# A change to a kernel

A Trainium2 kernel in raw Bass. Each change is traced through the code before it is run; then its result is given, and at the end why.

## The inputs

From the reference program:

~~~python
kernel_name = 'mk_flamingo_gated_d4_seqx_r8_b0d937'
~~~

The reference program's inputs, by name, type and shape:

~~~text
x: float32 [4, 256, 256]
ctx_1024: float32 [4, 256, 128]
g_xattn: float32 [4]
g_ffn: float32 [4]
L0_xattn_in_proj_w: float32 [256, 128]
L0_xattn_conv_w: float32 [256, 4]
L0_xattn_conv_b: float32 [256]
L0_xattn_x_proj_w: float32 [40, 256]
L0_xattn_dt_proj_w: float32 [256, 8]
L0_xattn_dt_proj_b: float32 [256]
L0_xattn_A_log: float32 [256, 16]
L0_xattn_D: float32 [256]
L0_ffn_w_gate: float32 [1024, 256]
L0_ffn_w_up: float32 [1024, 256]
L0_ffn_w_down: float32 [256, 1024]
L1_xattn_Wq: float32 [256, 2048]
L1_xattn_Wk: float32 [128, 2048]
L1_xattn_Wv: float32 [128, 2048]
L1_xattn_Wo: float32 [2048, 256]
L1_xattn_gq: float32 [128]
L1_xattn_gk: float32 [128]
L1_ffn_gate_w: float32 [16, 256]
L1_ffn_expert_gate_up: float32 [16, 352, 256]
L1_ffn_expert_down: float32 [16, 256, 176]
L1_ffn_shared_gate_up: float32 [1408, 256]
L1_ffn_shared_down: float32 [256, 704]
L1_ffn_shared_gate_vec: float32 [1, 256]
L2_xattn_Wq: float32 [128, 128]
L2_xattn_bq: float32 [128]
L2_xattn_Wk: float32 [128, 128]
L2_xattn_bk: float32 [128]
L2_ffn_W1: float32 [1024, 256]
L2_ffn_W2: float32 [256, 1024]
L2_ffn_W3: float32 [1024, 256]
L3_xattn_Wq: float32 [128, 128]
L3_xattn_bq: float32 [128]
L3_xattn_Wk: float32 [128, 128]
L3_xattn_bk: float32 [128]
L3_ffn_gate_weight: float32 [8, 256]
L3_ffn_gate_up_weights: float32 [8, 352, 256]
L3_ffn_down_weights: float32 [8, 256, 176]
L3_ffn_shared_gate_up: float32 [704, 256]
L3_ffn_shared_down: float32 [256, 352]
~~~

## The kernel

This version passes the check below. Parts that the changes do not touch are left out, as marked.

~~~python
def flamingo_kernel(nc, dram, out):
    import concourse.bass as bass
    from concourse import mybir
    from contextlib import ExitStack
    f32, bf16, f32r = mybir.dt.float32, mybir.dt.bfloat16, mybir.dt.float32r
    ALU, ACT = mybir.AluOpType, mybir.ActivationFunctionType
    AX = mybir.AxisListType.X
    P = 128
    DM, TOK, HALF = 256, 1024, 512
    NT, TH = TOK // P, HALF // P
    KC = DM // P
    NS = 16
    HEADS = 16
    HEADS2 = 2 * HEADS
    I0, I2 = 1024, 1024
    E1, F1, TOP1 = 16, 176, 4
    E3, F3, TOP3 = 8, 176, 2
    I1, I3 = 20 * F1, 10 * F3
    NJ = {1: -(-I1 // P), 2: I2 // P, 3: -(-I3 // P)}
    GU, WJ = 2 * KC * P, 2 * KC * P + DM
    J1A = 22
    MAGIC = 1.5 * 2.0 ** 23
    EPS = 1e-5
    SCALE = float(P) ** -0.5
    at = {"fixed": -(-nc.sbuf_base // 64) * 64}
    limit = nc.sbuf_usable_end
    def place(region, name, shape, dt=f32):
        size = 2 if dt == bf16 else 4
        for n in shape[1:]:
            size *= n
        size = -(-size // 64) * 64
        t = nc.alloc_sbuf_tensor_at(name, shape, dt, offset=at[region])
        at[region] += size
        assert at[region] <= limit, (name, at[region], limit)
        return t
# ... lines 36 to 46 left out
    ident = place("fixed", "ident_f", [P, P])
# ... lines 48 to 70 left out
    wvo = place("A1", "a1_wvo", [P, HEADS, DM])
# ... lines 72 to 74 left out
    aw = [place(f"AW{l}", f"am_w{n}{l}", [P, P]) for l in (2, 3) for n in "qk"]
    at["B"] = max(at["A1"], at["A2"])
    at["B0"] = at["B1"] = at["B3"] = at["B"]
    sel = {1: place("B1", "sel1", [96, NJ[1], P], bf16)}
    fr = {1: place("B1", "f1_router", [P, KC, 32])}
    f1a = place("B1", "f1_wa", [P, J1A, WJ])
    at["B1a"] = at["B1"]
    f1b = place("B1", "f1_wb", [P, NJ[1] - J1A, WJ])
    f3w = place("B3", "f3_w", [P, NJ[3], WJ])
    sel[3] = place("B3", "sel3", [96, NJ[3], P], bf16)
    fr[3] = place("B3", "f3_router", [P, KC, 32])
    w0raw = place("B0", "w0_raw", [P, 3, KC * I0])
    at["Bp"] = at["Bm"] = at["Bf"] = at["B0"]
    xpad0 = place("Bm", "m_xpad0", [P, 2, 2, DM + 3])
    u = [place("Bm", f"m_u{h}", [P, 2, HALF]) for h in range(2)]
    dlt = [place("Bm", f"m_delta{h}", [P, 2, HALF]) for h in range(2)]
    du0 = place("Bm", "m_du0", [P, 2, HALF])
    dA = [place("Bm", f"m_dA{i}", [P, 2, HALF]) for i in range(2)]
    dBu = [place("Bm", f"m_dBu{i}", [P, 2, HALF]) for i in range(2)]
    Bs = [place("Bm", f"m_Bs{i}", [P, HALF]) for i in range(3)]
    hst0 = place("Bm", "m_h", [P, 2, HALF])
    hC = [place("Bm", f"m_hC{i}", [P, 2, HALF]) for i in range(2)]
    bcs = [place("Bm", f"m_bc_split{h}", [96, HALF], bf16) for h in range(2)]
    zinv = place("Bm", "m_inv1", [P, 2, HALF])
    hst = [hst0, zinv]
    dts = zinv[0:8, 0, :]
    m_in = place("Bm", "m_in_w", [P, DM])
    m_bc = place("Bm", "m_bc_w", [P, 2, 96])
    m_dt = place("Bm", "m_dt_w", [P, 2, 8])
    m_dtw = place("Bm", "m_dtw", [8, DM])
    xq = [place("Bf", f"q_x{h}", [P, TH, DM], bf16) for h in range(2)]
    xqa = place("Bf", "q_xa", [P, TH, DM])
    xqT = [place("Bf", f"q_xT{h}", [P, KC, HALF], bf16) for h in range(2)]
    sg0 = [place("Bf", f"q_sg{i}", [P, I0]) for i in range(2)]
    h0 = [place("Bf", f"q_h{i}", [P, I0]) for i in range(2)]
    h0a = [place("Bf", f"q_ha{i}", [P, I0]) for i in range(2)]
    hq = place("Bf", "q_hq", [P, I0], bf16)
# ... lines 112 to 117 left out
    sel_bc = place("W0", "sel_bc", [96, 2 * NS, P], bf16)
# ... lines 119 to 122 left out
    PT = place("W1", "a_PT", [P, 2, HALF])
# ... lines 124 to 134 left out
    AQ = KC * P + P
# ... lines 136 to 158 left out
    SOFTPLUS = [(dA[0][:, :, :], dBu[0][:, :, :], hC[0][:, :, :], dA[1][:, :, :]),
                (hst0[:, :, :], dBu[1][:, :, :], hC[1][:, :, :], zinv[:, :, :])]
    BC_PARTS = [[Bs[h][0:96, 256 * p:256 * (p + 1)].bitcast(bf16) for p in range(2)] for h in range(2)]
    c_gate, c_cw, c_cb, c_dtb, c_al, c_D, c_gq, c_gk, c_b = 0, 8, 16, 18, 20, 52, 54, 55, 56
    stack = ExitStack()
    ps = stack.enter_context(nc.psum_tensor("psum", [P, 8, 512], f32))
    psb = ps[:, :, :].bitcast(bf16)
    sems = {}
    def S(name):
        if name not in sems:
            sems[name] = stack.enter_context(nc.semaphore(name))
        return sems[name]
    LOADS = [
# ... lines 172 to 185 left out
    ORDER = ["M", "F0", "A1", "F"]
    POOL_STEPS = [k for k, s in enumerate(ORDER) if s in ("M", "A1")]
    def begin(eng, k):
        if k:
            eng.wait_ge(S("pe_step"), k)
            eng.wait_ge(S("act_step"), k)
            eng.wait_ge(S("dve_step"), k)
            done = sum(1 for s in POOL_STEPS if s < k)
            if done:
                eng.wait_ge(S("pool_step"), done)
    def loaded(eng, *names):
        for n in names:
            group, count = load_count[n]
            eng.wait_ge(S("ld_" + group), count)
    def chain(eng, sem):
        n = [0]
        def link(ins):
            n[0] += 1
            ins.then_inc(S(sem), 1)
            eng.wait_ge(S(sem), n[0])
        return link
    def bc(ap, shape):
        return ap.to_broadcast(shape)
    gate_col = {"M": 0, "F0": 4, "A1": 1, "F1": 5, "A2": 2, "F2": 6, "A3": 3, "F3": 7}
# ... lines 210 to 215 left out
    FT = [(l, h, 2 * (l - 1) + h, j) for l in (1, 2, 3) for h in range(2) for j in range(NJ[l])]
    FN = len(FT)
    FIRST = [G0[l] + h * NJ[l] for l in (1, 2, 3) for h in range(2)] + [FN]
    ROUTED = [2 * NJ[1] if 2 * NJ[1] <= g < G0[3] else g if g < 2 * NJ[1] else g - 2 * NJ[2] for g in range(FN + 1)]
    beside = {}
    def put(place_, *what):
        beside.setdefault(place_, []).append(what)
    def put_norm(p, l, h, d=1):
        put(p, "stats", (f"F{l}", h))
        put(p + d, "normalise", (f"F{l}", h))
        put(p + 2 * d + 1, "xT", l, h, 0)
        put(p + 3 * d + 1, "xT", l, h, 1)
        if l != 2:
            put(p + 4 * d + 1, "logits", l, h)
            put(p + 5 * d + 1, "route", l, h)
            put(p + 7 * d + 1, "cmbT", l, h)
    def put_attention(p, l, h, d=1):
        put(p - 1, "residual", l - 1, h)
        put(p, "stats", (f"A{l}", h))
        put(p + 2 * d, "normalise", (f"A{l}", h))
        put(p + 3 * d, "aT", l, h, 0)
        put(p + 4 * d, "aT", l, h, 1)
        put(p + 5 * d, "apply", l, h, 0)
        put(p + 6 * d, "apply", l, h, 1)
        put_norm(p + 6 * d, l, h, d)
    def put_map(p, l):
        for s_ in range(14):
            put(p, "map", l, s_)
            if 2 <= s_ % 7 < 6:
                put(p + 1, "map_norm", l, s_)
                p += 2
            p += 2
# ... lines 248 to 252 left out
    for s_ in range(4):
        put(2 * FIRST[1] - 3 + 2 * s_, "mix", 2 * s_)
    put(2 * FIRST[1] + 6, "butterfly", 2)
    put(2 * FIRST[1] + 10, "butterfly", 4)
    put_attention(2 * FIRST[1] + 3, 2, 0, 4)
    put_map(2 * FIRST[1] + 12, 3)
    put_attention(2 * FIRST[2] + 3, 2, 1)
    put_attention(2 * FIRST[3] + 3, 3, 0)
    put(2 * FIRST[3] + 2, "router_w", 3)
    put_attention(2 * FIRST[4] + 3, 3, 1, 2)
    put(2 * FIRST[5] + 3, "residual", 3, 0)
    bank7 = [w for p in sorted(beside) for w in beside[p] if w[0] in ("xT", "logits", "cmbT", "map", "mix", "aT", "apply")]
    VALUE_AT = [2 * v for v in range(HEADS // 2)] + [NS + 6 + v for v in range(HEADS // 2)]
    def raw_w(l, j):
        if l == 1:
            return f1a[:, j, :] if j < J1A else f1b[:, j - J1A, :]
        return (f2w if l == 2 else f3w)[:, j, :]
    block = stack.enter_context(nc.Block())
    @block.sync
    def _(sp):
        reached = 0
        for name, dst, step, group in LOADS:
            if step > reached:
                if step == 4:
                    sp.wait_ge(S("f_wg"), G0[2])
                    sp.wait_ge(S("f_wd"), G0[2])
                    sp.wait_ge(S("f_cw"), G0[2])
                elif step == 0.5:
                    sp.wait_ge(S("wvo_copied"), HEADS // 2)
                else:
                    begin(sp, step)
# ... lines 284 to 291 left out
    def _(pe):
        mm = nc.tensor.matmul
        def transpose_norm(h, s, banks=(2, 3)):
            pe.wait_ge(S("ln_done"), ln_index[s])
            for c in range(KC):
                for t in range(TH):
                    last = nc.tensor.transpose(ps[:, banks[c], t * P:(t + 1) * P], xn[h][:, t, c * P:(c + 1) * P], ident[:, :])
            last.then_inc(S("xT_psum"), 1)
        def mm3(out, wh, wl, xh, xl, start, stop, **kw):
            mm(out, wh, xh, start=start, stop=False, **kw)
            mm(out, wh, xl, start=False, stop=False, **kw)
            return mm(out, wl, xh, start=False, stop=stop, **kw)
        def ssm(k):
# ... lines 305 to 324 left out
            def broadcast_B(g):
                if g:
                    pe.wait_ge(S("m_Bcopy"), g)
                mm(ps[:, 2, :], sel_bc[:, g % NS, :], bcs[g // NS][:, :], start=True, stop=True).then_inc(S("m_B"), 1)
            def output(h):
                pe.wait_ge(S("m_yz"), h + 1)
                for t in range(TH):
                    b, lb = t // 2, t % 2
                    for e in range(2):
                        last = nc.tensor.transpose(ps[:, 4 + t // 2, (t % 2) * DM + e * P:(t % 2) * DM + (e + 1) * P],
                                                   u[h][:, e, b * DM + lb * P:b * DM + (lb + 1) * P], ident[:, :])
                return last
            loaded(pe, "wvT0", "wo0")
            broadcast_B(0)
            broadcast_B(1)
            broadcast_B(2)
            for g in range(2 * NS + 1):
                if g:
                    pe.wait_ge(S("m_hC"), g)
                if g < 2 * NS:
                    mm(ps[:, 3, :], sel_bc[:, NS + g % NS, :], bcs[g // NS][:, :], start=True, stop=True).then_inc(S("m_C"), 1)
                if g + 3 < 2 * NS:
                    broadcast_B(g + 3)
                if g:
                    if g == NS + 1:
                        pe.wait_ge(S("m_y_read"), 1)
                    for e in range(2):
                        last = mm(ps[:, e, :], ident[:, :], hC[(g - 1) % 2][:, e, :], start=(g - 1) % NS == 0, stop=(g - 1) % NS == NS - 1)
                    last.then_inc(S("m_y"), 1)
                if g in VALUE_AT:
                    v = VALUE_AT.index(g)
                    if v == HEADS // 2:
                        loaded(pe, "wvT1", "wo1")
                        pe.wait_ge(S("m_res"), 1)
                    if v >= 2:
                        pe.wait_ge(S("wvo_copied"), v - 1)
                    if v == 3:
                        pe.wait_ge(S("w_scales"), 1)
                    mm(ps[:, 4 + v % 2, 0:DM], wvT[:, v % (HEADS // 2), :], wo[:, v % (HEADS // 2), :], start=True, stop=True).then_inc(S("wvo_psum"), 1)
                if g == 5:
                    pe.wait_ge(S("wvo_copied"), 2)
                    pe.wait_ge(S("wabs_part"), 1)
                    pe.wait_ge(S("ones_set"), 1)
                    mm(ps[:, 5, 256:259], ones[:, :], wabs[:, 0:3], start=True, stop=True).then_inc(S("wabs_sum"), 1)
                if g == NS + 2:
                    pe.wait_ge(S("wvo_copied"), HEADS // 2)
                    output(0).then_inc(S("m_out"), 1)
            pe.wait_ge(S("wvo_copied"), HEADS)
            output(1).then_inc(S("pe_step"), 1)
        def ffn0(k):
            def inputs(h):
                pe.wait_ge(S("q_xq"), h + 1)
                for c in range(KC):
                    for t in range(TH):
                        last = nc.tensor.transpose(psb[:, 2, c * HALF + t * P:c * HALF + (t + 1) * P],
                                                   xq[h][:, t, c * P:(c + 1) * P], identb[:, :])
                last.then_inc(S("q_xTp"), 1)
            def gate_up(t):
# ... lines 383 to 385 left out
                for n in range(2):
                    for w, b0, free in ((0, 3, "q_sg"), (1, 5, "q_h")):
# ... lines 388 to 391 left out
                        for c in range(KC):
                            last = mm(ps[:, b0 + n, :], xqT[h][:, c, (t % TH) * P:(t % TH + 1) * P],
                                      w0q[w][:, c * I0 + n * 512:c * I0 + (n + 1) * 512], start=c == 0, stop=c == KC - 1)
                        last.then_inc(S("q_gate" if w == 0 else "q_up"), 1)
            def down(t):
                pe.wait_ge(S("q_hT"), t + 1)
                if t >= 2:
                    pe.wait_ge(S("q_out"), t - 1)
                if t == 0:
                    pe.wait_ge(S("w0_ready"), 3)
                for j in range(I0 // P):
                    last = mm(ps[:, t % 2, 0:DM], hqT[:, j, :], w0q[2][:, j * DM:(j + 1) * DM], start=j == 0, stop=j == I0 // P - 1)
                last.then_inc(S("q_down"), 1)
            def hidden_T(t):
                pe.wait_ge(S("q_hq"), t + 1)
                if t:
                    pe.wait_ge(S("q_hT"), t)
                for j in range(I0 // P):
                    last = nc.tensor.transpose(psb[:, 7, j * P:(j + 1) * P], hq[:, j * P:(j + 1) * P], identb[:, :])
                last.then_inc(S("q_hTp"), 1)
# ... lines 412 to 448 left out
            def norm_transpose(i):
                pe.wait_ge(S("a_qsq"), i + 1)
                pe.wait_ge(S("a_ql"), i + 1)
                for t in range(TH):
                    last = mm(ps[:, 6, t:t + 1], qsq[:, t * P:(t + 1) * P], ones[:, 0:1], start=True, stop=True)
                last.then_inc(S("a_qn"), 1)
                pe.wait_ge(S("a_ktok"), i + 1)
                for t in range(TH):
                    last = nc.tensor.transpose(ps[:, 7, t * P:(t + 1) * P], ktok[:, t * P:(t + 1) * P], ident[:, :])
                last.then_inc(S("a_kt"), 1)
# ... lines 459 to 513 left out
        def use_bank7(w):
            n = bank7.index(w)
            if n:
                pe.wait_ge(S("b7_free"), n)
# ... lines 518 to 575 left out
        def ffns(k):
# ... lines 577 to 593 left out
            def combine(g):
                l, h, q, j = FT[g]
                if l == 2:
                    return
                if j == 0:
                    pe.wait_ge(S("b7_free"), bank7.index(("cmbT", l, h)) + 1)
                    loaded(pe, f"sel{l}")
                if ROUTED[g]:
                    pe.wait_ge(S("f_h"), ROUTED[g])
                mm(ps[:, 6, :], sel[l][:, j, :], cmbT[h][:, :], start=True, stop=True).then_inc(S("f_cw"), 1)
            def down(g):
                l, h, q, j = FT[g]
                if j == 0 and q:
                    pe.wait_ge(S("x_added"), q)
                pe.wait_ge(S("f_wd"), g + 1)
                pe.wait_ge(S("f_hl"), g + 1)
                for t in range(TH):
                    sl = slice(t * P, (t + 1) * P)
                    last = mm3(ps[:, t // 2, (t % 2) * DM:(t % 2 + 1) * DM], hh[g % 2][:, sl], hl[g % 2][:, sl],
                               wdh[g % 3][:, :], wdl[g % 3][:, :], j == 0 and t % 2 == 0, j == NJ[l] - 1, skip_group_check=True)
                last.then_inc(S("f_down"), 1)
# ... lines 615 to 637 left out
    def _(act):
        A = nc.scalar.activation
        link = chain(act, "act_chain")
        def copy(out_, in_):
            return A(out_, in_, ACT.Copy)
        def parts(i):
            if i >= 2:
                act.wait_ge(S("a_q"), i - 1)
                act.wait_ge(S("a_w"), i - 1)
            copy(awh[i % 2][:, 0:KC * P].rearrange("p (c n) -> p c n", c=KC), wq[:, :, (i % HEADS) * P:(i % HEADS + 1) * P])
            copy(awh[i % 2][:, KC * P:AQ], wk[:, (i % HEADS) * P:(i % HEADS + 1) * P]).then_inc(S("a_wh"), 1)
        def norm_T(n, banks, dst):
            act.wait_ge(S("xT_psum"), n)
            for c in range(KC):
                last = copy(dst[:, c, :], ps[:, banks[c], :])
            last.then_inc(S("xT_hi"), 1)
        def ssm(k):
# ... lines 655 to 669 left out
            def sum_weights(i):
                loaded(act, "w0raw")
                return A(w_values[:, :], w0raw[:, i, :], ACT.Abs, accum_out=wabs[:, i:i + 1])
            for h in range(2):
                act.wait_ge(S("m_dbl"), h + 1)
                if h:
                    act.wait_ge(S("m_dpre"), h)
                copy(dts[:, :], ps[0:8, 3 + 4 * h, :]).then_inc(S("m_dts"), 1)
                copy(BC_PARTS[h][0], ps[0:96, 2 + 4 * h, :]).then_inc(S("m_p1"), 1)
                if h:
                    for i in range(2):
# ... lines 681 to 694 left out
                y, w, lnw, inv = SOFTPLUS[h]
                act.wait_ge(S("m_w"), h + 1)
                A(lnw, w, ACT.Ln).then_inc(S("m_ln"), 1)
            for h in range(2):
                y, w, lnw, inv = SOFTPLUS[h]
                act.wait_ge(S("m_ln"), h + 1)
                A(inv, lnw, ACT.Exp, scale=-1.0).then_inc(S("m_lnw"), 1)
            def copy_B(g):
                act.wait_ge(S("m_B"), g + 1)
                if g >= 3:
                    act.wait_ge(S("m_dBu"), g - 2)
                copy(Bs[g % 3][:, :], ps[:, 2, :]).then_inc(S("m_Bcopy"), 1)
            act.wait_ge(S("m_bcs"), 2)
            copy_B(0)
            copy_B(1)
            link(sum_weights(1))
            sum_weights(2).then_inc(S("wabs_part"), 1)
            for g in range(2 * NS):
                h, n = g // NS, g % NS
                if n == 0:
                    act.wait_ge(S("m_du"), h + 1)
                for e in range(2):
                    if g:
                        act.wait_ge(S("m_h"), 2 * (g - 1) + e + 1)
                    A(ps[:, 6 + e, :].rearrange("p (b l) -> p b l", b=2)[:, :, 1:DM],
                      dlt[h][:, e, :].rearrange("p (b l) -> p b l", b=2)[:, :, 1:DM],
                      ACT.Exp, scale=negA[:, e, n:n + 1]).then_inc(S("m_dA"), 1)
                    if e == 0 and g + 2 < 2 * NS:
                        copy_B(g + 2)
                if g - 2 in VALUE_AT:
                    v = VALUE_AT.index(g - 2)
                    act.wait_ge(S("wvo_psum"), v + 1)
                    copy(wvo[:, v, :], ps[:, 4 + v % 2, 0:DM]).then_inc(S("wvo_copied"), 1)
            act.wait_ge(S("w_scales"), 1)
            for i in range(3):
                link(A(w0raw[:, i, :], w0raw[:, i, :], ACT.Identity, scale=winv[:, i:i + 1], bias=magic[:, :]))
                A(w0raw[:, i, :], w0raw[:, i, :], ACT.Identity, bias=nmagic[:, :]).then_inc(S("w0_round"), 1)
            copy(scratch[:, 0:8], tg[:, :]).then_inc(S("act_step"), 1)
        def ffn0(k):
            def inputs(h):
                act.wait_ge(S("q_xTp"), h + 1)
                copy(xqT[h][:, :, :].rearrange("p c t -> p (c t)"), psb[:, 2, :]).then_inc(S("q_xT"), 1)
            inputs(0)
            for t in range(NT + 2):
                if t < NT:
                    if t % TH == 0:
# ... lines 741 to 749 left out
                if t == NT - 2:
                    copy(ch[:, :], ctxT[:, :]).then_inc(S("a_ch"), 1)
                    loaded(act, "wq", "wk")
                    parts(0)
# ... lines 754 to 761 left out
                if t >= 2:
                    act.wait_ge(S("q_hTp"), t - 1)
                    if t >= 3:
                        act.wait_ge(S("q_down"), t - 2)
                    copy(hqT[:, :, :].rearrange("p j t -> p (j t)"), psb[:, 7, :]).then_inc(S("q_hT"), 1)
            copy(scratch[:, 0:8], tg[:, :]).then_inc(S("act_step"), 1)
        def attn1(k):
            def value_parts(i):
                if i >= 2:
                    act.wait_ge(S("a_out"), i - 1)
                copy(voh[i % 2][:, :], wvo[:, i % HEADS, :]).then_inc(S("a_voh"), 1)
            def squares(i):
                act.wait_ge(S("a_k"), i + 1)
                if i:
                    act.wait_ge(S("a_qn"), i)
                A(ksq[:, :], ps[:, 7, :], ACT.Square).then_inc(S("a_ksq"), 1)
                act.wait_ge(S("a_q"), i + 1)
                act.wait_ge(S("a_rks"), i + 1)
                A(qsq[:, :], ps[:, 6, :], ACT.Square).then_inc(S("a_qsq"), 1)
                if i > 1:
                    act.wait_ge(S("a_s"), i - 1)
                copy(qh[i % 2][:, :], ps[:, 6, :]).then_inc(S("a_qh"), 1)
            def keys_hi(i):
                act.wait_ge(S("a_kt"), i + 1)
                act.wait_ge(S("gqk_ready"), 1)
                A(kh[:, :], ps[:, 7, :], ACT.Copy, scale=gqk[:, :]).then_inc(S("a_kh"), 1)
            def ac_hi(i):
                act.wait_ge(S("a_ac"), i + 1)
                if i:
                    act.wait_ge(S("a_out"), i)
                copy(ah[:, :], ps[:, 4, :]).then_inc(S("a_ah"), 1)
            norm_T(1, (6, 7), xTh)
            squares(0)
            keys_hi(0)
            for i in range(HEADS2 + 1):
# ... lines 797 to 806 left out
                if i:
                    act.wait_ge(S("a_pt"), i)
                    if i > 1:
                        act.wait_ge(S("a_ac"), i - 1)
                    copy(PT[:, :, :], ps[:, 4:6, :]).then_inc(S("a_pts"), 1)
                if i + 1 < HEADS2:
                    keys_hi(i + 1)
# ... lines 814 to 824 left out
            ac_hi(HEADS2 - 1)
            copy(scratch[:, 0:8], tg[:, :]).then_inc(S("act_step"), 1)
        def bank7_put(w):
            act.wait_ge(S("b7_put"), bank7.index(w) + 1)
        def side(place_):
            for w in beside.get(place_, ()):
                kind = w[0]
                if kind == "xT":
                    _, l, h, c = w
                    bank7_put(w)
                    copy(xTp[h][0][:, c, :], ps[:, 7, :]).then_inc(S("f_xT_hi"), 1)
                elif kind == "aT":
                    bank7_put(w)
                    copy(xnT[:, w[3], :], ps[:, 7, :]).then_inc(S("b7_free"), 1)
                elif kind == "route":
                    _, l, h = w
# ... lines 841 to 859 left out
            def gu_hi(g):
                l, h, q, j = FT[g]
                if j == 0:
                    loaded(act, {1: "f1a", 2: "f2w", 3: "f3w"}[l])
                if l == 1 and j == J1A:
                    loaded(act, "f1b")
                if g >= 2:
                    act.wait_ge(S("f_gu"), g - 1)
                copy(wgh[g % 2][:, :], raw_w(l, j)[:, 0:GU]).then_inc(S("f_wgh"), 1)
            def d_hi(g):
                l, h, q, j = FT[g]
                if l == 2 and j == 0:
                    act.wait_ge(S("w2_mixed"), 2)
                if g >= 3:
                    act.wait_ge(S("f_down"), g - 2)
                copy(wdh[g % 3][:, :], raw_w(l, j)[:, GU:WJ]).then_inc(S("f_wdh"), 1)
            def rows_hi(g):
                if FT[g][0] == 2:
                    act.wait_ge(S("f_m"), g + 1)
                else:
                    act.wait_ge(S("f_h"), ROUTED[g] + 1)
                if g >= 2:
                    act.wait_ge(S("f_down"), g - 1)
                copy(hh[g % 2][:, :], sg[g % 2][:, :]).then_inc(S("f_hh"), 1)
# ... lines 884 to 917 left out
    def _(dve):
        V = nc.vector
        link = chain(dve, "dve_chain")
        n_tail = [0]
        def stats(h):
            n_tail[0] += 1
            for t in range(TH):
                last = V.bn_stats(bst[:, t, :], x[:, h * TH + t, :])
            link(last)
            for t in range(TH):
                last = V.bn_aggr(mv[:, t, :], bst[:, t, :])
            link(last)
            V.tensor_scalar(ve[:, :], mv[:, :, 1], EPS, None, ALU.add).then_inc(S("ln_var"), 1)
        def normalise(h, dst):
            dve.wait_ge(S("ln_rstd"), n_tail[0])
            for t in range(TH):
                last = V.tensor_scalar(dst[:, t, :], x[:, h * TH + t, :], mv[:, t, 0:1], rstd[:, t:t + 1],
                                       ALU.subtract, ALU.mult)
            last.then_inc(S("ln_done"), 1)
        def tail(h):
            stats(h)
            normalise(h, xn[h])
        def residual(s, h, bank=0):
            xv = x[:, h * TH:(h + 1) * TH, :].rearrange("p t d -> p (t d)")
            c = gate_col[s]
            link(V.scalar_tensor_tensor(xv, ps[:, bank:bank + 2, :].rearrange("p a n -> p (a n)"), tg[:, c:c + 1], xv, ALU.mult, ALU.add))
        def x_lo(n, banks, hi, lo):
            dve.wait_ge(S("xT_hi"), n)
            for c in range(KC):
                last = V.tensor_tensor(lo[:, c, :], ps[:, banks[c], :], hi[:, c, :].bitcast(f32), ALU.subtract)
            last.then_inc(S("xT_ready"), 1)
        def quantise_weights():
            dve.wait_ge(S("wabs_sum"), 1)
            link(V.tensor_scalar(wscale[:, :], ps[:, 5, 256:259], 1.0 / (DM * I0), EPS, ALU.mult, ALU.add))
            V.reciprocal(winv[:, :], wscale[:, :]).then_inc(S("w_scales"), 1)
            dve.wait_ge(S("w_scales"), 1)
        def quantise(i):
            dve.wait_ge(S("w0_round"), i + 1)
            V.tensor_scalar(w0q[i][:, :], w0raw[:, i, :], 1.0, -1.0, ALU.min, ALU.max).then_inc(S("w0_ready"), 1)
            dve.wait_ge(S("w0_ready"), i + 1)
        def ssm(k):
# ... lines 959 to 968 left out
            for h in range(2):
                dve.wait_ge(S("m_xcopy"), h + 1)
                other = (dA[0], dA[1])[h]
                for e in range(2):
                    for c in range(4):
# ... lines 974 to 981 left out
                        else:
                            V.scalar_tensor_tensor(dst, src, w, prev, ALU.mult, ALU.add).then_inc(S("m_conv"), 1)
            loaded(dve, "x")
            tail(0)
            for h in range(2):
# ... lines 987 to 993 left out
                V.tensor_copy(bcs[h][32:64, :], p2[32:64, :])
                V.tensor_copy(bcs[h][64:96, :], r2[64:96, :]).then_inc(S("m_bcs"), 1)
                dve.wait_ge(S("m_bcs"), h + 1)
                if h == 0:
                    tail(1)
            for h in range(2):
                y, w, lnw, inv = SOFTPLUS[h]
                dve.wait_ge(S("m_ex"), h + 1)
                V.tensor_scalar(w, y, 1.0, None, ALU.add).then_inc(S("m_w"), 1)
                dve.wait_ge(S("m_w"), h + 1)
                link(V.scalar_tensor_tensor(du[h][:, :, :], w, 1.0, y, ALU.subtract, ALU.subtract))
# ... lines 1005 to 1008 left out
            def delta(h):
                y, w, lnw, inv = SOFTPLUS[h]
                dve.wait_ge(S("m_lnw"), h + 1)
                link(V.tensor_tensor(du[h][:, :, :], du[h][:, :, :], inv, ALU.mult))
                link(V.tensor_tensor(dlt[h][:, :, :], dlt[h][:, :, :], du[h][:, :, :], ALU.subtract))
                if h == 0:
                    for e in range(2):
                        V.memset(ps[:, 6 + e, :].rearrange("p (b l) -> p b l", b=2)[:, :, 0:1], 0.0)
                V.tensor_tensor(du[h][:, :, :], dlt[h][:, :, :], u[h][:, :, :], ALU.mult).then_inc(S("m_du"), 1)
            delta(0)
            delta(1)
            def gated(h):
                dve.wait_ge(S("m_y"), (h + 1) * NS)
                for e in range(2):
                    last = V.scalar_tensor_tensor(dlt[h][:, e, :], u[h][:, e, :], small[:, c_D + e:c_D + e + 1], ps[:, e, :], ALU.mult, ALU.add)
                last.then_inc(S("m_y_read"), 1)
                dve.wait_ge(S("m_y_read"), h + 1)
                dve.wait_ge(S("m_z"), h + 1)
                for e in range(2):
                    last = V.tensor_tensor(u[h][:, e, :].rearrange("p (b l) -> p b l", b=2), dlt[h][:, e, :].rearrange("p (b l) -> p b l", b=2),
                                           xn[h][:, :, :].rearrange("p (b e) l -> p e b l", e=2)[:, e], ALU.mult)
                last.then_inc(S("m_yz"), 1)
            for g in range(2 * NS + 1):
                if g < 2 * NS:
                    dve.wait_ge(S("m_dBu"), g + 1)
                    if g >= 2:
                        dve.wait_ge(S("m_hC"), g - 1)
                    for e in range(2):
                        dve.wait_ge(S("m_dA"), 2 * g + e + 1)
                        V.tensor_tensor_scan(hst[g % 2][:, e, :], ps[:, 6 + e, :], dBu[g % 2][:, e, :], 0.0, ALU.mult, ALU.add).then_inc(S("m_h"), 1)
                if g:
                    dve.wait_ge(S("m_h"), 2 * g)
                    dve.wait_ge(S("m_C"), g)
                    if g >= 3:
                        dve.wait_ge(S("m_y"), g - 2)
                    V.tensor_tensor(hC[(g - 1) % 2][:, :, :], hst[(g - 1) % 2][:, :, :], bc(ps[:, 3, :].unsqueeze(1), [P, 2, HALF]),
                                    ALU.mult).then_inc(S("m_hC"), 1)
                if g == 6:
                    quantise_weights()
                if g == NS + 1:
                    gated(0)
                if g == NS + 4:
                    dve.wait_ge(S("m_out"), 1)
                    residual("M", 0, 4)
                    V.tensor_copy(scratch[:, 12:13], epsc[:, :]).then_inc(S("m_res"), 1)
                if g == NS + 5:
                    stats(0)
                if g == NS + 8:
                    normalise(0, xn[0])
            gated(1)
            quantise(0)
            dve.wait_ge(S("pe_step"), k + 1)
            residual("M", 1, 4)
            V.tensor_copy(scratch[:, 8:9], epsc[:, :]).then_inc(S("dve_step"), 1)
        def ffn0(k):
            def quantise_x(h):
                q = qs[h]
                am_, s_, r_, su = q[:, 4:8], q[:, 8:12], q[:, 12:16], q[:, 16:20]
                link(V.tensor_reduce(am_, xn[h][:, :, :], AX, ALU.max, apply_absolute_value=True))
                link(V.tensor_scalar(s_, am_, 1.0 / 127.0, EPS, ALU.mult, ALU.add))
# ... lines 1069 to 1077 left out
            def output(t):
                dve.wait_ge(S("q_down"), t + 1)
                V.scalar_tensor_tensor(x[:, t, :], ps[:, t % 2, 0:DM], qs[t // TH][:, 20 + t % TH:21 + t % TH], x[:, t, :],
                                       ALU.mult, ALU.add).then_inc(S("q_out"), 1)
            def within_8_bits(t):
                dve.wait_ge(S("q_r"), t + 1)
                if t:
                    dve.wait_ge(S("q_hTp"), t)
                V.tensor_scalar(hq[:, :], h0a[t % 2][:, :], 127.0, -128.0, ALU.min, ALU.max).then_inc(S("q_hq"), 1)
# ... lines 1087 to 1125 left out
        def attn1(k):
            x_lo(1, (6, 7), xTh, xTl)
            stats(1)
            def key_norms(i):
                dve.wait_ge(S("a_ksq"), i + 1)
                if i:
                    dve.wait_ge(S("a_rk"), i)
                V.tensor_reduce(rks[:, :], ksq[:, :].rearrange("p (t d) -> p t d", t=TH), AX, ALU.add).then_inc(S("a_rks"), 1)
            def queries_lo(i):
                dve.wait_ge(S("a_qh"), i + 1)
                V.tensor_tensor(ql[i % 2][:, :], ps[:, 6, :], qh[i % 2][:, :].bitcast(f32), ALU.subtract).then_inc(S("a_ql"), 1)
            def keys_scaled(i):
                dve.wait_ge(S("a_rk"), i + 1)
                if i:
                    dve.wait_ge(S("a_kt"), i)
                V.tensor_tensor(ktok[:, :].rearrange("p (t d) -> p t d", t=TH), ps[:, 7, :].rearrange("p (t d) -> p t d", t=TH),
                                bc(rk[:, :].unsqueeze(2), [P, TH, P]), ALU.mult).then_inc(S("a_ktok"), 1)
            def query_norms(i):
                dve.wait_ge(S("a_qn"), i + 1)
                if i:
                    dve.wait_ge(S("a_rq"), i)
                V.tensor_copy(rqs[:, :], ps[:, 6, 0:TH]).then_inc(S("a_rqs"), 1)
            def keys_lo(i):
                dve.wait_ge(S("a_kh"), i + 1)
                V.scalar_tensor_tensor(kl[:, :], ps[:, 7, :], gqk[:, :], kh[:, :].bitcast(f32), ALU.mult, ALU.subtract).then_inc(S("a_kT"), 1)
            def ac_lo(i):
                dve.wait_ge(S("a_ah"), i + 1)
                V.tensor_tensor(al[:, :], ps[:, 4, :], ah[:, :].bitcast(f32), ALU.subtract).then_inc(S("a_al"), 1)
# ... lines 1154 to 1195 left out
        def take_logits(l, h):
            e = E1 if l == 1 else E3
            nl = e + 1 if l == 1 else e
            V.tensor_copy(rl[:, :, 0:nl], ps[:, 7, 0:TH * 32].rearrange("p (t n) -> p t n", t=TH)[:, :, 0:nl]).then_inc(S("b7_free"), 1)
            dve.wait_ge(S("b7_free"), bank7.index(("logits", l, h)) + 1)
            V.memset(rp[:, :, e:24], -1.0)
            link(V.tensor_reduce(rc[:, 0, :], rl[:, :, 0:e], AX, ALU.max))
            V.tensor_tensor(rw[:, :, 0:e], rl[:, :, 0:e], bc(rc[:, 0, :].unsqueeze(2), [P, TH, e]), ALU.subtract).then_inc(S("f_shift"), 1)
# ... lines 1204 to 1231 left out
        def bank7_put(w):
            dve.wait_ge(S("b7_put"), bank7.index(w) + 1)
# ... lines 1234 to 1309 left out
            def weighted(g):
                dve.wait_ge(S("f_m"), g + 1)
                dve.wait_ge(S("f_cw"), ROUTED[g] + 1)
                V.tensor_tensor(sg[g % 2][:, :], sg[g % 2][:, :], ps[:, 6, :], ALU.mult).then_inc(S("f_h"), 1)
# ... lines 1314 to 1347 left out
    def _(pool):
        G = nc.gpsimd
        n_rstd = [0]
        def rstd_of():
            n_rstd[0] += 1
            pool.wait_ge(S("ln_var"), n_rstd[0])
            G.tensor_tensor(rstd[:, :], ve[:, :], mhalf[:, :], ALU.pow).then_inc(S("ln_rstd"), 1)
        def parts(i):
            pool.wait_ge(S("a_wh"), i + 1)
            G.tensor_tensor(awl[i % 2][:, 0:KC * P].rearrange("p (c n) -> p c n", c=KC), wq[:, :, (i % HEADS) * P:(i % HEADS + 1) * P],
                            awh[i % 2][:, 0:KC * P].bitcast(f32).rearrange("p (c n) -> p c n", c=KC), ALU.subtract)
            G.tensor_tensor(awl[i % 2][:, KC * P:AQ], wk[:, (i % HEADS) * P:(i % HEADS + 1) * P], awh[i % 2][:, KC * P:AQ].bitcast(f32),
                            ALU.subtract).then_inc(S("a_w"), 1)
        def context_lo():
            pool.wait_ge(S("a_ch"), 1)
            G.tensor_tensor(cl[:, :], ctxT[:, :], ch[:, :].bitcast(f32), ALU.subtract).then_inc(S("a_ctx"), 1)
        def value_parts(i):
            pool.wait_ge(S("a_voh"), i + 1)
            G.tensor_tensor(vol[i % 2][:, :], wvo[:, i % HEADS, :], voh[i % 2][:, :].bitcast(f32), ALU.subtract).then_inc(S("a_vol"), 1)
        def norms(i):
            pool.wait_ge(S("a_rks"), i + 1)
            if i:
                pool.wait_ge(S("a_ktok"), i)
            G.tensor_scalar(rk[:, :], rks[:, :], 1.0 / P, EPS, ALU.mult, ALU.add).then_inc(S("a_rk_var"), 1)
            pool.wait_ge(S("a_rk_var"), i + 1)
            G.tensor_tensor(rk[:, :], rk[:, :], mhalf[:, :], ALU.pow).then_inc(S("a_rk"), 1)
        def norm_q(i):
            pool.wait_ge(S("a_rqs"), i + 1)
            if i > 1:
                pool.wait_ge(S("a_exp"), i - 1)
            G.tensor_scalar(rq[i % 2][:, :], rqs[:, :], 1.0 / P, EPS, ALU.mult, ALU.add).then_inc(S("a_rq_var"), 1)
            pool.wait_ge(S("a_rq_var"), i + 1)
            G.tensor_tensor(rq[i % 2][:, :], rq[i % 2][:, :], mhalf[:, :], ALU.pow).then_inc(S("a_rq"), 1)
        def gu_lo(g):
            l, h, q, j = FT[g]
            pool.wait_ge(S("f_wgh"), g + 1)
            G.tensor_tensor(wgl[g % 2][:, :], raw_w(l, j)[:, 0:GU], wgh[g % 2][:, :].bitcast(f32), ALU.subtract).then_inc(S("f_wg"), 1)
        def d_lo(g):
            l, h, q, j = FT[g]
            pool.wait_ge(S("f_wdh"), g + 1)
            G.tensor_tensor(wdl[g % 3][:, :], raw_w(l, j)[:, GU:WJ], wdh[g % 3][:, :].bitcast(f32), ALU.subtract).then_inc(S("f_wd"), 1)
        def router_lo(l):
            pool.wait_ge(S("r_wh"), 1 if l == 1 else 2)
            G.tensor_tensor(wrl[:, :, :], fr[l][:, :, :], wrh[:, :, :].bitcast(f32), ALU.subtract).then_inc(S("r_w"), 1)
        def side(place_):
            for w in beside.get(place_, ()):
                if w[0] == "stats":
                    rstd_of()
                elif w[0] == "router_w":
                    router_lo(3)
        pool.wait_ge(S("mhalf_set"), 1)
        rstd_of()
        rstd_of()
        for k, s in enumerate(ORDER):
# ... lines 1402 to 1408 left out
            if s == "A1":
# ... lines 1410 to 1413 left out
                for i in range(HEADS2 + 1):
# ... lines 1415 to 1422 left out
                    if i < HEADS2:
                        pool.wait_ge(S("a_ri"), i + 1)
                        G.tensor_tensor(Pm[i % 2][:, :, :], Pm[i % 2][:, :, :], bc(ri[:, :].unsqueeze(2), [P, TH, DM]), ALU.mult).then_inc(S("a_pn"), 1)
                    if i == HEADS + 2:
                        rstd_of()
                pool.wait_ge(S("a_pn"), HEADS2)
                G.tensor_copy(scratch[:, 16:17], mhalf[:, 0:1]).then_inc(S("pool_step"), 1)
                continue
# ... lines 1431 to 1434 left out
                gu_lo(1)
                d_lo(0)
                for g in range(FN):
                    side(2 * g)
                    if g + 2 < FN:
                        gu_lo(g + 2)
                    if g + 1 < FN:
                        d_lo(g + 1)
                    side(2 * g + 1)
                continue
            if s == "M":
                begin(pool, k)
                for g in range(2 * NS):
                    pool.wait_ge(S("m_Bcopy"), g + 1)
                    pool.wait_ge(S("m_du"), g // NS + 1)
                    if g >= 2:
                        pool.wait_ge(S("m_h"), 2 * (g - 1))
                    G.tensor_tensor(dBu[g % 2][:, :, :], du[g // NS][:, :, :], bc(Bs[g % 3][:, :].unsqueeze(1), [P, 2, HALF]),
                                    ALU.mult).then_inc(S("m_dBu"), 1)
                    if g == NS + 7:
                        rstd_of()
                pool.wait_ge(S("m_dBu"), 2 * NS)
                G.tensor_copy(scratch[:, 16:17], mhalf[:, 0:1]).then_inc(S("pool_step"), 1)
    stack.close()
def kernel(**inputs):
    import numpy as np
    import ml_dtypes
    import concourse.bacc as bacc
    from concourse import mybir
    from concourse.bass_utils import run_bass_kernel_spmd
    f = {k: np.asarray(v) for k, v in inputs.items()}
    P = 128
    def rows(w):
        return w.reshape(-1, P, w.shape[1]).transpose(1, 0, 2)
    def pad_rows(w):
        n = -(-w.shape[0] // P) * P
        return np.concatenate([w, np.zeros((n - w.shape[0], w.shape[1]), w.dtype)])
# ... lines 1472 to 1483 left out
    def selector(owner, width, parts, rows_=96):
        s = np.zeros((rows_, width), np.float32)
        for p in parts:
            s[p + owner, np.arange(width)] = 1.0
        return s.astype(ml_dtypes.bfloat16)
    def experts(e, fdim, shared_width):
        n = e * fdim + shared_width
        owner = np.minimum(np.arange(n) // fdim, e)
        full = -(-n // P) * P
        s = np.zeros((96, full), ml_dtypes.bfloat16)
        s[:, :n] = selector(owner, n, (0, 32, 64))
        return s.reshape(96, -1, P)
# ... lines 1496 to 1501 left out
    def tiles(gate, up, down):
        n = -(-gate.shape[0] // P)
        g, u_, d = (pad_rows(w) for w in (gate, up, down))
        gu = [w.reshape(n, P, 2, P).transpose(3, 0, 2, 1).reshape(P, n, 256) for w in (g, u_)]
        return np.concatenate(gu + [d.reshape(n, P, 256).transpose(1, 0, 2)], 2)
    def experts_and_shared(gu, shared_gu, down, shared_down):
        w, ws = gu.shape[1] // 2, shared_gu.shape[0] // 2
        gate, up = (np.concatenate([gu[:, p * w:(p + 1) * w].reshape(-1, 256), shared_gu[p * ws:(p + 1) * ws]]) for p in (0, 1))
        return tiles(gate, up, np.concatenate([down.transpose(0, 2, 1).reshape(-1, 256), shared_down.T]))
    def router(w):
        return rows(np.concatenate([w, np.zeros((32 - w.shape[0], 256), w.dtype)]).T)
# ... lines 1513 to 1535 left out
    for name, a in arrays.items():
        a = np.ascontiguousarray(a)
        given["in_" + name] = a
        t = nc.dram_tensor("in_" + name, a.shape, mybir.dt.from_np(a.dtype), kind="ExternalInput").ap()
        dram[name] = t
    out = nc.dram_tensor("out_x", (P, 8, 256), mybir.dt.float32, kind="ExternalOutput").ap()
# ... lines 1542 to 1545 left out
~~~

## The check

Each version is built for the chip and then run in the instruction-level simulator with its race detector on. The run must end, and the outputs must be finite and agree with the reference within bounds. A version can fail by a data race, a semaphore race, a deadlock, NaN or inf, wrong values, a read of memory that it has not written, or a refusal by the build. The simulator fills memory that was never written with NaN and refuses most reads of bytes that still belong to an earlier tile.

## Change 1, to the kernel above

~~~diff
--- before.py
+++ after.py
@@ -84,7 +84,8 @@
     sel[3] = place("B3", "sel3", [96, NJ[3], P], bf16)
     fr[3] = place("B3", "f3_router", [P, KC, 32])
     w0raw = place("B0", "w0_raw", [P, 3, KC * I0])
-    at["Bp"] = at["Bm"] = at["Bf"] = at["B0"]
+    at["Bp"] = at["Bm"] = at["Bf"] = at["Bc"] = at["B0"]
+    Cs = place("Bc", "m_Cs", [P, HALF])
     xpad0 = place("Bm", "m_xpad0", [P, 2, 2, DM + 3])
     u = [place("Bm", f"m_u{h}", [P, 2, HALF]) for h in range(2)]
     dlt = [place("Bm", f"m_delta{h}", [P, 2, HALF]) for h in range(2)]
@@ -96,7 +97,8 @@
     hC = [place("Bm", f"m_hC{i}", [P, 2, HALF]) for i in range(2)]
     bcs = [place("Bm", f"m_bc_split{h}", [96, HALF], bf16) for h in range(2)]
     zinv = place("Bm", "m_inv1", [P, 2, HALF])
-    hst = [hst0, zinv]
+    hst = [hst0, zinv, dA[0]]
+    hC.append(dA[1])
     dts = zinv[0:8, 0, :]
     m_in = place("Bm", "m_in_w", [P, DM])
     m_bc = place("Bm", "m_bc_w", [P, 2, 96])
@@ -262,7 +264,10 @@
     put_attention(2 * FIRST[4] + 3, 3, 1, 2)
     put(2 * FIRST[5] + 3, "residual", 3, 0)
     bank7 = [w for p in sorted(beside) for w in beside[p] if w[0] in ("xT", "logits", "cmbT", "map", "mix", "aT", "apply")]
-    VALUE_AT = [2 * v for v in range(HEADS // 2)] + [NS + 6 + v for v in range(HEADS // 2)]
+    POOL_HC = [g for g in range(2 * NS) if g % 2 == 0]
+    def pool_hc(g):
+        return sum(1 for r in POOL_HC if r < g)
+    VALUE_AT = [2 * v for v in range(HEADS // 2)] + [NS + 7 + v for v in range(HEADS // 2)]
     def raw_w(l, j):
         if l == 1:
             return f1a[:, j, :] if j < J1A else f1b[:, j - J1A, :]
@@ -338,18 +343,23 @@
             broadcast_B(0)
             broadcast_B(1)
             broadcast_B(2)
-            for g in range(2 * NS + 1):
-                if g:
-                    pe.wait_ge(S("m_hC"), g)
+            for g in range(2 * NS + 2):
                 if g < 2 * NS:
+                    if g:
+                        pe.wait_ge(S("m_hC"), g)
+                    if pool_hc(g):
+                        pe.wait_ge(S("m_Ccopy"), pool_hc(g))
                     mm(ps[:, 3, :], sel_bc[:, NS + g % NS, :], bcs[g // NS][:, :], start=True, stop=True).then_inc(S("m_C"), 1)
                 if g + 3 < 2 * NS:
                     broadcast_B(g + 3)
-                if g:
-                    if g == NS + 1:
+                if g >= 2:
+                    if g == NS + 2:
                         pe.wait_ge(S("m_y_read"), 1)
+                    pe.wait_ge(S("m_hC"), g - 1)
+                    if pool_hc(g - 1):
+                        pe.wait_ge(S("m_hCp"), pool_hc(g - 1))
                     for e in range(2):
-                        last = mm(ps[:, e, :], ident[:, :], hC[(g - 1) % 2][:, e, :], start=(g - 1) % NS == 0, stop=(g - 1) % NS == NS - 1)
+                        last = mm(ps[:, e, :], ident[:, :], hC[(g - 2) % 3][:, e, :], start=(g - 2) % NS == 0, stop=(g - 2) % NS == NS - 1)
                     last.then_inc(S("m_y"), 1)
                 if g in VALUE_AT:
                     v = VALUE_AT.index(g)
@@ -366,7 +376,7 @@
                     pe.wait_ge(S("wabs_part"), 1)
                     pe.wait_ge(S("ones_set"), 1)
                     mm(ps[:, 5, 256:259], ones[:, :], wabs[:, 0:3], start=True, stop=True).then_inc(S("wabs_sum"), 1)
-                if g == NS + 2:
+                if g == NS + 3:
                     pe.wait_ge(S("wvo_copied"), HEADS // 2)
                     output(0).then_inc(S("m_out"), 1)
             pe.wait_ge(S("wvo_copied"), HEADS)
@@ -704,6 +714,11 @@
                 if g >= 3:
                     act.wait_ge(S("m_dBu"), g - 2)
                 copy(Bs[g % 3][:, :], ps[:, 2, :]).then_inc(S("m_Bcopy"), 1)
+            def copy_C(g):
+                act.wait_ge(S("m_hC"), g + 1)
+                if pool_hc(g):
+                    act.wait_ge(S("m_hCp"), pool_hc(g))
+                copy(Cs[:, :], ps[:, 3, :]).then_inc(S("m_Ccopy"), 1)
             act.wait_ge(S("m_bcs"), 2)
             copy_B(0)
             copy_B(1)
@@ -721,10 +736,15 @@
                       ACT.Exp, scale=negA[:, e, n:n + 1]).then_inc(S("m_dA"), 1)
                     if e == 0 and g + 2 < 2 * NS:
                         copy_B(g + 2)
+                if g - 2 in POOL_HC:
+                    copy_C(g - 2)
                 if g - 2 in VALUE_AT:
                     v = VALUE_AT.index(g - 2)
                     act.wait_ge(S("wvo_psum"), v + 1)
                     copy(wvo[:, v, :], ps[:, 4 + v % 2, 0:DM]).then_inc(S("wvo_copied"), 1)
+            copy_C(2 * NS - 2)
+            act.wait_ge(S("wvo_psum"), HEADS)
+            copy(wvo[:, HEADS - 1, :], ps[:, 4 + (HEADS - 1) % 2, 0:DM]).then_inc(S("wvo_copied"), 1)
             act.wait_ge(S("w_scales"), 1)
             for i in range(3):
                 link(A(w0raw[:, i, :], w0raw[:, i, :], ACT.Identity, scale=winv[:, i:i + 1], bias=magic[:, :]))
@@ -1031,29 +1051,33 @@
             for g in range(2 * NS + 1):
                 if g < 2 * NS:
                     dve.wait_ge(S("m_dBu"), g + 1)
-                    if g >= 2:
-                        dve.wait_ge(S("m_hC"), g - 1)
+                    if g >= 3:
+                        dve.wait_ge(S("m_hC"), g - 2)
+                        dve.wait_ge(S("m_hCp"), pool_hc(g - 2))
                     for e in range(2):
                         dve.wait_ge(S("m_dA"), 2 * g + e + 1)
-                        V.tensor_tensor_scan(hst[g % 2][:, e, :], ps[:, 6 + e, :], dBu[g % 2][:, e, :], 0.0, ALU.mult, ALU.add).then_inc(S("m_h"), 1)
+                        V.tensor_tensor_scan(hst[g % 3][:, e, :], ps[:, 6 + e, :], dBu[g % 2][:, e, :], 0.0, ALU.mult, ALU.add).then_inc(S("m_h"), 1)
                 if g:
                     dve.wait_ge(S("m_h"), 2 * g)
                     dve.wait_ge(S("m_C"), g)
-                    if g >= 3:
-                        dve.wait_ge(S("m_y"), g - 2)
-                    V.tensor_tensor(hC[(g - 1) % 2][:, :, :], hst[(g - 1) % 2][:, :, :], bc(ps[:, 3, :].unsqueeze(1), [P, 2, HALF]),
-                                    ALU.mult).then_inc(S("m_hC"), 1)
+                    if g >= 4:
+                        dve.wait_ge(S("m_y"), g - 3)
+                    if g - 1 in POOL_HC:
+                        V.tensor_tensor(hC[(g - 1) % 3][:, 0, :], hst[(g - 1) % 3][:, 0, :], ps[:, 3, :], ALU.mult).then_inc(S("m_hC"), 1)
+                    else:
+                        V.tensor_tensor(hC[(g - 1) % 3][:, :, :], hst[(g - 1) % 3][:, :, :], bc(ps[:, 3, :].unsqueeze(1), [P, 2, HALF]),
+                                        ALU.mult).then_inc(S("m_hC"), 1)
                 if g == 6:
                     quantise_weights()
-                if g == NS + 1:
+                if g == NS + 2:
                     gated(0)
-                if g == NS + 4:
+                if g == NS + 5:
                     dve.wait_ge(S("m_out"), 1)
                     residual("M", 0, 4)
                     V.tensor_copy(scratch[:, 12:13], epsc[:, :]).then_inc(S("m_res"), 1)
-                if g == NS + 5:
+                if g == NS + 6:
                     stats(0)
-                if g == NS + 8:
+                if g == NS + 9:
                     normalise(0, xn[0])
             gated(1)
             quantise(0)
@@ -1444,6 +1468,11 @@
                 continue
             if s == "M":
                 begin(pool, k)
+                def hc_half(g):
+                    pool.wait_ge(S("m_Ccopy"), pool_hc(g) + 1)
+                    if g >= 3:
+                        pool.wait_ge(S("m_y"), g - 2)
+                    G.tensor_tensor(hC[g % 3][:, 1, :], hst[g % 3][:, 1, :], Cs[:, :], ALU.mult).then_inc(S("m_hCp"), 1)
                 for g in range(2 * NS):
                     pool.wait_ge(S("m_Bcopy"), g + 1)
                     pool.wait_ge(S("m_du"), g // NS + 1)
@@ -1451,8 +1480,11 @@
                         pool.wait_ge(S("m_h"), 2 * (g - 1))
                     G.tensor_tensor(dBu[g % 2][:, :, :], du[g // NS][:, :, :], bc(Bs[g % 3][:, :].unsqueeze(1), [P, 2, HALF]),
                                     ALU.mult).then_inc(S("m_dBu"), 1)
-                    if g == NS + 7:
+                    if g - 3 in POOL_HC:
+                        hc_half(g - 3)
+                    if g == NS + 8:
                         rstd_of()
+                hc_half(2 * NS - 2)
                 pool.wait_ge(S("m_dBu"), 2 * NS)
                 G.tensor_copy(scratch[:, 16:17], mhalf[:, 0:1]).then_inc(S("pool_step"), 1)
     stack.close()
~~~

### Trace

1. Hunks in order.
 - Layout: `Cs` `[P, HALF]` is placed in a new region "Bc" that starts at `at["B0"]`.
 - `hst` gains `dA[0]` and `hC` gains `dA[1]`.
 - `POOL_HC` is the even g and `pool_hc(g)` counts evens below g. The second half of `VALUE_AT` moves from NS+6 to NS+7.
 - PE loop: 34 trips. The C matmul into bank 3 gains a wait on `m_Ccopy`. The identity matmul trails by two and waits on `m_hC` and `m_hCp`. `output(0)` moves to g = 19.
 - ACT: `copy_C` copies bank 3 to `Cs` and increments `m_Ccopy`. It is called at trip g for g-2, with a tail call for 30 and a tail copy for value 15.
 - DVE: three-deep `hst` and `hC`, new waits, half-width products for even g, and later trips for `gated`, `residual`, `stats` and `normalise`.
 - Pool: `hc_half` writes `hC[g % 3][:, 1, :]` and increments `m_hCp`. `rstd_of` moves to NS+8.

2. Layout of `Cs`. "Bc" and "Bm" both start at `at["B0"]`, so `Cs` (2048 bytes per partition) lies on the first half of `xpad0` (4·259·4 = 4144 bytes). Is `xpad0` still live when `Cs` is first written? `copy_C(0)` begins with `act.wait_ge(S("m_hC"), g + 1)`. DVE gives that increment in its scan loop, long after the printed convolution loop, whose results fed `u` and `delta`. Some `xpad0` accesses are in left-out ssm lines, but the printed ones are over. `xq[0]` shares the bytes too and belongs to ffn0. The printed lines show no clash here.

3. `dA[0]` as `hst[2]` and `dA[1]` as `hC[2]`. SOFTPLUS[0] uses `dA[0]` as y and `dA[1]` as inv. The y readers precede `m_w`, `m_ln` and `m_lnw`, and inv is read in `delta(0)` by a linked instruction. The first scan into `dA[0]` is at DVE g = 2 and the first product into `dA[1]` at g = 3. SOFTPLUS[1] uses `hst0` and `zinv`, as before. `SOFTPLUS` names `hC[0]` and `hC[1]` by index, so the append does not shift them. Reuse is ordered.

4. Operands of the new instructions. `hc_half` reads `hst` and `Cs` and writes `hC`, all in SBUF, so GpSimd touches no PSUM. ACT reads bank 3 and writes SBUF. DVE's half product has one PSUM input, `ps[:, 3, :]`. These are legal.

5. Bank 3 users for g = 0. PE writes it, DVE reads it for hC(0) and increments `m_hC` to 1. `copy_C(0)` waits for `m_hC` ≥ 1, so the two readers do not collide. PE's next write waits for `m_hC` ≥ 1 and, since `pool_hc(1)` = 1, for `m_Ccopy` ≥ 1. The data is protected; whether those waits can be met depends on where ACT issues `copy_C(0)`.

6. PE by hand.
 - Before the loop `broadcast_B(0)`, `(1)`, `(2)` bring `m_B` to 3, given `m_Bcopy` ≥ 1 and ≥ 2 from ACT's `copy_B(0)` and `copy_B(1)`.
 - Trip 0: no waits, `m_C` = 1, then `broadcast_B(3)` waits `m_Bcopy` ≥ 3 and makes `m_B` = 4. Value 0 follows.
 - Trip 1: `wait_ge(m_hC, 1)`, then `pe.wait_ge(S("m_Ccopy"), pool_hc(g))` for 1. Only after these come the C matmul and `broadcast_B(4)`, which would make `m_B` = 5.

7. ACT by hand.
 - Before its loop: `copy_B(0)` and `copy_B(1)`.
 - Trip 0: dA for e = 0, `copy_B(2)` (needs `m_B` ≥ 3, met), dA for e = 1. g-2 = -2, no `copy_C`.
 - Trip 1: waits `m_h` ≥ 1, then `copy_B(3)` needs `m_B` ≥ 4 (PE trip 0 gives it) and `m_dBu` ≥ 1 (met). g-2 = -1, no `copy_C`.
 - Trip 2: dA for e = 0 after `m_h` ≥ 3, then `if e == 0 and g + 2 < 2 * NS: copy_B(g + 2)` is `copy_B(4)`. Its first line is `act.wait_ge(S("m_B"), g + 1)`, so `m_B` ≥ 5.
 - `copy_C(0)` comes after the whole e loop of trip 2.

8. Do steps 6 and 7 form a cycle? PE is held in trip 1 on `m_Ccopy` ≥ 1. The only instruction that increments `m_Ccopy` is in `copy_C`, whose first call is behind `copy_B(4)` in ACT's stream. `copy_B(4)` is held on `m_B` ≥ 5. The fifth increment of `m_B` is only `broadcast_B(4)`, which stands behind PE's `m_Ccopy` wait in trip 1. Each engine's stream executes its waits in order, so neither can step past. The cycle is closed.

9. Could another call break it? The calls to `broadcast_B` are the three before the loop and `broadcast_B(g + 3)` inside it. The calls to `copy_C` are the loop call and `copy_C(2 * NS - 2)` after it. The C write for trip 1 was formerly gated by `m_hC` alone, which DVE reaches without ACT's trip 2: hC(0) needs `m_h` ≥ 2 and `m_C` ≥ 1, after scan 1, which needs ACT's trip 1 only. The new wait supplies the missing edge. No timing avoids it.

10. The others at the stop. DVE finishes scan 1 and hC(0). For scan 2 it needs `m_dBu` ≥ 3 (Pool g = 2: `m_Bcopy` ≥ 3, `m_h` ≥ 2, available) and dA e = 0, present, then `m_dA` ≥ 6, which ACT gives only after `copy_B(4)`. DVE stops there. Pool's g = 3 gets `m_Bcopy` ≥ 4 and `m_h` ≥ 4, computes dBu(3), then `hc_half(0)` waits `m_Ccopy` ≥ 1 and stops too.

11. Remaining places, briefly. The identity matmul in trip g waits `m_hC` ≥ g-1 and `pool_hc(g-1)`, which counts g-2 when even, so both halves of hC are complete. `hst` reuse at DVE g waits `m_hC` ≥ g-2 and `pool_hc(g-2)`, covering g-3. `hC` reuse waits `m_y` ≥ g-3 on DVE (tile g-1) and g-2 on Pool (tile g), the same distance. Value 15 at PE trip 30 is copied by the ACT tail, so `wvo_copied` reaches 16. `gated(0)` at DVE 18 needs `m_y` ≥ 16, given in PE trip 17, before PE's `m_y_read` wait in trip 18. These counts agree, but the run does not reach most of them.

12. Weighing. The data accesses are guarded, and no race precedes the stop on the printed lines. The finding is certain on every schedule: PE trip 1 waits for `copy_C(0)`, ACT's `copy_B(4)` in front of it waits for PE's trip 1 `broadcast_B(4)`. The forecast is a deadlock early in the state-space loop.

Verdict before the run: it deadlocks (chance of passing: 2 in 100).

### Result

The version deadlocked.

~~~text
DeadlockException: Deadlock detected!
simulate(): machine quiescent with 11 timeline(s) still parked — deadlock:
  Core 0: ACT waits for PE, PE waits for ACT.
  Core 0: ACT is stuck at I-6963 (EventSemaphore, just before kernel.py:652): m_B (Sem133) is 4 and must be >= 5. PE I-310 (Matmult, kernel.py:333) would add 1, but comes 1 instruction after I-308, where PE is stuck; 27 more instructions would add to it.
  Core 0: PE is stuck at I-308 (Matmult, kernel.py:352): m_Ccopy (Sem138) is 0 and must be >= 1. ACT I-6968 (Activation, kernel.py:652) would add 1, but comes 3 instructions after I-6963, where ACT is stuck; 15 more instructions would add to it.
  Core 0: DVE is stuck at I-9576 (TensorScalarPtr, kernel.py:1059): m_dA (Sem209) is 5 and must be >= 6. ACT I-6966 (Activation, kernel.py:734) would add 1, but comes 2 instructions after I-6963, where ACT is stuck; 58 more instructions would add to it.
  Core 0: PL is stuck at I-12406 (TensorTensor, kernel.py:1475): m_Ccopy (Sem138) is 0 and must be >= 1. ACT I-6968 (Activation, kernel.py:652) would add 1, but comes 3 instructions after I-6963, where ACT is stuck; 15 more instructions would add to it.
  Core 0: SP is stuck at I-234 (DMACopy, kernel.py:291): wv
~~~

## Trying a fix

Step 8 found this cycle: PE's wait at kernel.py:352 sees `m_Ccopy` 0 of 1, ACT's `copy_B(4)` sees `m_B` 4 of 5. `broadcast_B(g + 3)` never uses bank 3, so a repair can free it from that wait, with bank 3's guard kept.

~~~diff
--- before.py
+++ after.py
@@ -345,4 +345,6 @@
             broadcast_B(2)
             for g in range(2 * NS + 2):
+                if g + 3 < 2 * NS:
+                    broadcast_B(g + 3)
                 if g < 2 * NS:
                     if g:
@@ -351,6 +353,4 @@
                         pe.wait_ge(S("m_Ccopy"), pool_hc(g))
                     mm(ps[:, 3, :], sel_bc[:, NS + g % NS, :], bcs[g // NS][:, :], start=True, stop=True).then_inc(S("m_C"), 1)
-                if g + 3 < 2 * NS:
-                    broadcast_B(g + 3)
                 if g >= 2:
                     if g == NS + 2:
~~~

PE trip g now needs only `m_Bcopy` ≥ g+3 from ACT trip g before `broadcast_B(g + 3)`, so ACT trip g+1 reaches `copy_C(g - 1)` and frees odd C matmuls; the tail call serves trip 31. Traced through `gated(0)`, values 8 to 15 and the last two y matmuls, the counts close. The risk is a race the stop hid, chiefly `Cs` over `xpad0` or the reused `dA` tiles in left-out lines; it looks small. Chance of passing: 88 in 100.

The patched version passed the check.

The run confirms that the hoist cures the deadlock and that the loop then runs to its end with correct values; the patched version was not run on a chip. It gives up a little freedom in trip 0: C matmul 0 now stands behind `broadcast_B(3)` and its `m_Bcopy` wait, so it can no longer be issued before ACT's `copy_B(2)`. From trip 1 on, the `m_Ccopy` wait that change 1 added already puts the C matmul behind ACT's `copy_B(g + 2)`. The whole change stays, but no run tested its other hunks alone.

## Why change 1 failed

The deciding rule comes from the code: an engine does not pass its own wait, so an increment behind that wait cannot arrive. In the original kernel the C matmul waited for `m_hC` alone, and DVE reaches `m_hC` = 1 without ACT's trip 2.

A chip would hang too, since the Trainium skill's page "Debugging Trainium Hangs" lists unsatisfiable semaphore waits as a cause; not run on a chip.

The trace in hindsight. The forecast was right. Steps 6 to 8 decided it, by running PE trip 1 against ACT trip 2, and step 9 showed that no other call supplies the increment. Step 10's stops for DVE and Pool also hold.

Step 3 is false in part: "The y readers precede `m_w`, `m_ln` and `m_lnw`". The `scalar_tensor_tensor` that writes `du[h]` also reads y, and it is issued after the wait on `m_w`. It is linked on DVE, so it still completes before the later scan into `dA[0]`.

Step 2's layout check rested partly on left-out ssm lines. The patched version keeps that layout and the counts of step 11, and it passed, so the simulator found no fault there.

To carry over. When a change adds a wait on another engine to a software-pipelined loop, list the increments that stand behind the new wait. Then check, in the first trips and wherever the pattern of waits changes, whether the other engine needs one of them, directly or through a third engine, before it reaches the increment that is waited for.
